# A change to a kernel

A Trainium2 kernel in Tile for eight cores. Each change is traced through the code before it is run; then its result is given, and at the end why.

## The inputs

From the reference program:

~~~python
kernel_name = 'mk_adj_preln_d2_adj_r2_8a7747'
~~~

The reference program's inputs, by name, type and shape, before any split over the cores:

~~~text
x: bfloat16 [1354, 128]
adj: bfloat16 [1354, 1354]
L0_gnn_weight: bfloat16 [128, 128]
L0_gnn_bias: bfloat16 [128]
L1_gnn_Wq: bfloat16 [1024, 128]
L1_gnn_Wk: bfloat16 [1024, 128]
L1_gnn_Wv: bfloat16 [1024, 128]
L1_gnn_Wo: bfloat16 [128, 1024]
~~~

## The kernel

This version passes the check below.

~~~python
import math
import concourse.bass as bass
from concourse import mybir, bass_isa
from concourse.masks import make_identity
BF = mybir.dt.bfloat16
F32 = mybir.dt.float32
AF = mybir.ActivationFunctionType
OP = mybir.AluOpType
AX = mybir.AxisListType
ET = mybir.EngineType
N = 1354
D = 128
H = 8
NT = 11
TAIL = N - 128 * (NT - 1)
HPC = 16
GPC = HPC * N
R = 170
GP = R * 128
QC = 452
AC = 339
ATMAX = 0.5 * math.log(1.996 / 0.004)
SCALE = D ** -0.5
QKMAX = 20.0
QKLIM = (QKMAX / SCALE) ** 2
SUMLO, SUMHI = math.exp(-5.0), math.exp(30.0)
def input_shard_spec():
    return {}
def tsz(t):
    return 128 if t < NT - 1 else TAIL
def kernel(tc, ins, outs):
    nc = tc.nc
    x, adj = ins["x"], ins["adj"]
    W, bias = ins["L0_gnn_weight"], ins["L0_gnn_bias"]
    Wo = ins["L1_gnn_Wo"]
    out = outs[0]
    V_, S_, P_, T_ = nc.vector, nc.scalar, nc.gpsimd, nc.tensor
    pid = nc.sync.partition_id()
    r0 = nc.sync.snap(pid * 169 + (pid // 4), min_val=0, max_val=1184)
    off = nc.sync.snap((pid % 4) * 32, min_val=0, max_val=96)
    off_p = (nc.gpsimd.partition_id() % 4) * 32
    off_a = (nc.scalar.partition_id() % 4) * 32
    import contextlib
    with contextlib.ExitStack() as es:
        cs = es.enter_context(tc.sbuf_pool(name="cs", bufs=1))
        ps = es.enter_context(tc.psum_pool(name="ps", bufs=2))
        dr = es.enter_context(tc.tile_pool(name="dr", bufs=1, space=bass.MemoryType.DRAM))
        es2 = contextlib.ExitStack()
        pr = es2.enter_context(tc.sbuf_pool(name="pr", bufs=1))
        def pS(dtype=F32):
            if dtype is F32:
                return ps.tile([128, 3, 512], F32, name="S", tag="S")
            return ps.tile([128, 3072], BF, name="Sb", tag="S")
        def pA(dtype=F32):
            if dtype is F32:
                return ps.tile([128, 512], F32, name="A", tag="A")
            return ps.tile([128, 1024], BF, name="Ab", tag="A")
        es.enter_context(tc.manual_schedule(engines={ET.PE, ET.Activation, ET.DVE, ET.Pool, ET.SP}))
        xo = cs.tile([128, 2, D], BF, name="xo")
        V_.memset(xo[:], 0.0)
        Ws = cs.tile([128, D], BF, name="Ws")
        nc.scalar.dma_start(out=Ws[:], in_=W[:, :])
        brow = cs.tile([128, D], BF, name="brow")
        nc.scalar.dma_start(out=brow[:], in_=bias[:].partition_broadcast(128))
        wraw = {}
        def load_w(nm, eng):
            w = pr.tile([128, H, D], BF, name="w" + nm)
            pat = "(h j) d -> j h d" if nm == "v" else "(j h) d -> j h d"
            eng.dma_start(out=w[:], in_=ins["L1_gnn_W" + nm][:, :].rearrange(pat, h=H))
            wraw[nm] = w
        load_w("k", nc.scalar)
        load_w("q", nc.scalar)
        S_.preload_act_table_set("natural_log_exp_and_others")
        nc.sync.dma_start(out=xo[:, 0, :], in_=x[bass.ds(r0, 128), :])
        nc.sync.dma_start(out=xo[0:42, 1, :], in_=x[bass.ds(r0 + 128, 42), :])
        ao = pr.tile([128, 2, N], BF, name="ao")
        nc.sync.dma_start(out=ao[:, 0, :], in_=adj[bass.ds(r0, 128), :])
        nc.sync.dma_start(out=ao[0:42, 1, :], in_=adj[bass.ds(r0 + 128, 42), :])
        ad = pr.tile([128, NT, N], BF, name="ad")
        for c0 in range(0, N, 384):
            c1 = min(c0 + 384, N)
            nc.sync.dma_start(out=ad[:, 0:10, c0:c1], in_=adj[0:1280, c0:c1].rearrange("(t p) m -> p t m", p=128))
            nc.sync.dma_start(out=ad[0:TAIL, 10, c0:c1], in_=adj[1280:N, c0:c1])
        ident = cs.tile([128, 128], BF, name="ident")
        make_identity(nc, ident[:])
        hp = cs.tile([128, 4], F32, name="hp")
        P_.memset(hp[:], 0.5)
        xt = cs.tile([128, 2, D + 2], BF, name="xt")
        P_.memset(xt[:], 0.0)
        sup = cs.tile([128, 2, D], F32, name="sup")
        P_.memset(sup[:], 0.0)
        lnb = cs.tile([128, 1], F32, name="lnb")
        P_.memset(lnb[:], -20.0 * math.log(2.0))
        eps = cs.tile([128, 1], F32, name="eps")
        P_.memset(eps[:], 1e-5)
        wo = cs.tile([128, 128, H], BF, name="wo")
        qT = cs.tile([128, HPC, QC], BF, name="qT")
        kT = cs.tile([128, HPC, N], BF, name="kT")
        E = cs.tile([128, NT, 3 * QC], BF, name="E")
        mcol = cs.tile([128, 1], F32, name="mcol")
        bnd = cs.tile([128, 8], F32, name="bnd")
        Vt = cs.tile([128, HPC, NT, 32], BF, name="Vt")
        P_.memset(E[:, :, N:], 1.0)
        P_.memset(qT[:, :, 450:452], 0.0)
        dq0 = {nm: dr.tile([H, 24 * 128], BF, name="d0" + nm) for nm in "qk"}
        dv0 = dr.tile([24 * 128, H], BF, name="dv0")
        dq = {nm: dr.tile([H, GP], BF, name="d" + nm) for nm in "qk"}
        dvn = dr.tile([GP, H], BF, name="dvn")
        dO = dr.tile([18, GP + 96], BF, name="dO")
        mrow = cs.tile([1, 4], F32, name="mrow")
        P_.memset(mrow[:], 0.0)
        P_.memset(mrow[:, 0:1], 1.0)
        P_.memset(mcol[:], 1.0)
        fill = cs.tile([18, 128], BF, name="fill")
        P_.memset(fill[:], 0.0)
        P_.memset(bnd[:], 0.0)
        dm = dr.tile([4, 1], F32, name="dm")
        nc.sync.dma_start(out=dm[:, :].rearrange("a b -> b a"), in_=mrow[:])
        nc.sync.dma_start(out=mcol[0:1, :], in_=dm[bass.ds(pid % 4, 1), :])
        nc.sync.dma_start(out=dO[:, 0:96], in_=fill[:, 0:96])
        nc.sync.dma_start(out=dO[:, 96 + GPC:GP + 96], in_=fill[:, 0:GP - GPC])
        def late_setup():
            P_.memset(Vt[:], 0.0)
            P_.memset(Vt[:, :, :, 8:9], 1.0)
        _c = [0]
        def col(n=2, dt=F32):
            _c[0] += 1
            return cs.tile([128, n], dt, name=f"c{_c[0]}")
        def div(o, a, b):
            q = col(a.shape[1])
            V_.reciprocal(q[:], b[:])
            V_.tensor_mul(o[:], a[:], q[:])
        blocks = ((0, 128), (128, R))
        junk = cs.tile([128, D], F32, name="junk")
        junk2 = cs.tile([128, D], F32, name="junk2")
        bn2, bnv, bt, b0, b1, bth, bf_, y2, y21, zc = [col(1) for _ in range(10)]
        V_.scalar_tensor_tensor(junk2[:], brow[:], 1.0, brow[:], OP.mult, OP.mult, accum_out=bn2[:])
        P_.tensor_tensor(bnv[:], bn2[:], hp[:, 0:1], OP.pow)
        P_.tensor_scalar_max(bnv[:], bnv[:], 1e-15)
        st = cs.tile([128, 2, 6], F32, name="st")
        mv = cs.tile([128, 2, 2], F32, name="mv")
        g = cs.tile([128, 2, D], BF, name="g")
        for b in range(2):
            V_.bn_stats(st[:, b, :], xo[:, b, :])
        for b in range(2):
            V_.bn_aggr(mv[:, b, :], st[:, b, :])
        for b in range(2):
            V_.tensor_scalar(g[:, b, :], xo[:, b, :], mv[:, b, 0:1], 0.0, OP.subtract, OP.max)
        ve, rve, sg, xn2, r, xn = [col() for _ in range(6)]
        V_.tensor_scalar_add(ve[:], mv[:, :, 1], 1e-5)
        V_.reciprocal(rve[:], ve[:])
        pW = pA(BF)
        T_.transpose(pW[:, 0:128], Ws[:], ident[:])
        WT = cs.tile([128, D], BF, name="WT")
        S_.activation(WT[:], pW[:, 0:128], AF.Copy)
        S_.activation(bt[:], bnv[:], AF.Exp, scale=-2.0)
        pg = pA(BF)
        for b in range(2):
            T_.transpose(pg[:, b * 128:b * 128 + 128], g[:, b, :], ident[:])
        gT = cs.tile([128, 256], BF, name="gT")
        V_.tensor_copy(gT[:], pg[:, 0:256])
        for b in range(2):
            S_.activation(junk[:], g[:, b, :], AF.Square, accum_out=sg[:, b:b + 1])
        Gp = pA()
        for b in range(2):
            T_.matmul(Gp[:, 160 * b:160 * b + 128], lhsT=gT[:, b * 128:b * 128 + 128], rhs=WT[:], start=True, stop=True)
        P_.tensor_tensor(r[:], rve[:], hp[:, 0:2], OP.pow)
        V_.tensor_mul(xn2[:], sg[:], rve[:])
        V_.tensor_scalar(b0[:], bt[:], -1.0, 1.0, OP.mult, OP.add)
        V_.tensor_scalar_add(b1[:], bt[:], 1.0)
        V_.tensor_scalar_max(xn2[:], xn2[:], 1e-30)
        P_.tensor_tensor(xn[:], xn2[:], hp[:, 0:2], OP.pow)
        gq = col()
        for b in range(2):
            S_.activation(junk[:], Gp[:, 160 * b:160 * b + 128], AF.Square, accum_out=gq[:, b:b + 1])
        div(bth, b0, b1)
        V_.tensor_scalar_min(bth[:], bth[:], 0.996)
        mxn2, mxn, imx, dh2, k0 = [col() for _ in range(5)]
        V_.tensor_mul(mxn2[:], gq[:], rve[:])
        V_.tensor_scalar_max(mxn2[:], mxn2[:], 1e-30)
        P_.tensor_tensor(mxn[:], mxn2[:], hp[:, 0:2], OP.pow)
        load_w("v", nc.gpsimd)
        div(bf_, bth, bnv)
        V_.tensor_mul(y2[:], bth[:], bth[:])
        hbr = cs.tile([128, D], F32, name="hbr")
        V_.tensor_scalar_mul(hbr[:], brow[:], bf_[:])
        V_.tensor_scalar_add(y21[:], y2[:], 1.0)
        aoT = pr.tile([128, 16, R], BF, name="aoT")
        ao_p = []
        def ao_flip(b):
            p = pS(BF)
            pv = p[:].rearrange("p (t c) -> p t c", c=256)
            kk = (128, 42)[b]
            for c in range(8):
                m0 = 169 * c + c // 4 + 128 * b
                T_.transpose(pv[0:kk, c, 0:128], ao[:, 0, m0:m0 + kk], ident[:])
                T_.transpose(pv[0:kk, c, 128:R], ao[0:42, 1, m0:m0 + kk], ident[0:42, 0:42])
            ao_p.append(pv)
        ao_flip(0)
        def artanh2(src, cap):
            nd, ln, o = col(4), col(4), col()
            V_.tensor_scalar(nd[:, 0:2], src, cap, 1.0, OP.min, OP.add)
            V_.tensor_scalar(nd[:, 2:4], src, cap, 1.0, OP.min, OP.subtract)
            V_.tensor_scalar_mul(nd[:, 2:4], nd[:, 2:4], -1.0)
            S_.activation(ln[:], nd[:], AF.Ln)
            V_.tensor_sub(o[:], ln[:, 0:2], ln[:, 2:4])
            return o
        at1 = artanh2(xn[:], 0.99999988)
        div(k0, at1, xn)
        s2, tt, t1, t0, al, k1 = [col() for _ in range(6)]
        V_.tensor_mul(s2[:], mxn[:], k0[:])
        S_.activation(tt[:], s2[:], AF.Exp, scale=-1.0)
        zb = cs.tile([128, 1], BF, name="zb")
        V_.scalar_tensor_tensor(junk2[:], WT[:], 1.0, hbr[:], OP.mult, OP.mult, accum_out=zc[:])
        V_.reciprocal(imx[:], mxn[:])
        V_.tensor_copy(zb[:], zc[:])
        for b in range(2):
            T_.matmul(Gp[:, 160 * b + 128:160 * b + 129], lhsT=gT[:, b * 128:b * 128 + 128], rhs=zb[:], start=True, stop=True,
                      skip_group_check=True)
        ao_flip(1)
        V_.tensor_scalar(t0[:], tt[:], -1.0, 1.0, OP.mult, OP.add)
        V_.tensor_scalar_add(t1[:], tt[:], 1.0)
        div(al, t0, t1)
        V_.tensor_scalar_min(al[:], al[:], 0.996)
        dsrc = Gp[:, 0:320].rearrange("p (b c) -> p b c", c=160)[:, :, 128]
        V_.scalar_tensor_tensor(dh2[:], dsrc, 2.0, r[:], OP.mult, OP.mult)
        V_.tensor_mul(k1[:], imx[:], dh2[:])
        xy2, x2, Ap, Q, q_, P1, u_, w_, den, rd, rd2, am = [col() for _ in range(12)]
        V_.tensor_mul(xy2[:], al[:], k1[:])
        V_.tensor_mul(x2[:], al[:], al[:])
        V_.tensor_mul(am[:], al[:], imx[:])
        V_.tensor_scalar_add(Ap[:], xy2[:], y21[:])
        V_.tensor_scalar(Q[:], x2[:], -1.0, 1.0, OP.mult, OP.add)
        V_.scalar_tensor_tensor(q_[:], x2[:], y2[:], xy2[:], OP.mult, OP.add)
        V_.tensor_mul(P1[:], Ap[:], al[:])
        V_.tensor_mul(u_[:], Ap[:], xy2[:])
        V_.tensor_scalar(den[:], q_[:], 1.0, 1e-15, OP.add, OP.max)
        V_.tensor_mul(P1[:], P1[:], P1[:])
        V_.scalar_tensor_tensor(w_[:], Q[:], y2[:], u_[:], OP.mult, OP.add)
        V_.reciprocal(rd[:], den[:])
        V_.tensor_mul(w_[:], w_[:], Q[:])
        V_.tensor_mul(rd2[:], rd[:], rd[:])
        h2, hn, ac, bc, ihn, ra = [col() for _ in range(6)]
        V_.tensor_add(h2[:], P1[:], w_[:])
        V_.tensor_mul(h2[:], h2[:], rd2[:])
        V_.tensor_scalar_max(h2[:], h2[:], 1e-30)
        def warm(n):
            p = pA()
            for _ in range(n):
                T_.matmul(p[:, 0:512], lhsT=ident[:], rhs=ao[:, 0, 0:512], start=True, stop=True)
        def e_step(t):
            m = tsz(t)
            p = pS(BF)
            for n in range(NT):
                k = tsz(n)
                T_.transpose(p[0:m, n * 128:n * 128 + k], ad[0:k, n, t * 128:t * 128 + m], ident[0:k, 0:k])
            S_.activation(E[0:m, t, 0:N], p[0:m, 0:N], AF.Exp, scale=2.0)
        S_.activation(aoT[:, 0:8, :], ao_p[0][:, 0:8, 0:R], AF.Copy)
        S_.activation(hn[:], h2[:], AF.Ln, scale=float(2.0 ** 40))
        S_.activation(hn[:], hn[:], AF.Exp, scale=0.5, bias=lnb[:])
        V_.tensor_mul(ac[:], Ap[:], am[:])
        V_.tensor_mul(rd2[:], r[:], rd[:])
        V_.tensor_mul(ac[:], ac[:], rd2[:])
        V_.tensor_mul(bc[:], Q[:], rd[:])
        V_.tensor_scalar_mul(ac[:], ac[:], 0.5)
        V_.tensor_scalar_mul(bc[:], bc[:], 0.5)
        at2_ = artanh2(hn[:], 0.996)
        e_step(0)
        V_.reciprocal(ihn[:], hn[:])
        V_.tensor_mul(ra[:], at2_[:], ihn[:])
        V_.tensor_mul(ac[:], ac[:], ra[:])
        V_.tensor_mul(xt[:, :, D], bc[:], ra[:])
        for b, (c0, c1) in enumerate(blocks):
            V_.tensor_scalar_mul(xt[0:c1 - c0, b, 0:D], Gp[0:c1 - c0, 160 * b:160 * b + 128], ac[0:c1 - c0, b:b + 1])
        xe = cs.tile([128, 8, 2 * (D + 2)], BF, name="xe")
        with tc.collective(replica_groups=[list(range(8))], shared_outs=[xe[:]], sems=1) as cc:
            (recv,) = cc.sems
            cc.remote_dma_broadcast_einops(xe[:], xt[:].rearrange("p b f -> p (b f)"), remote_sem=recv,
                                           repeat="R p f -> S p R f")
            nc.gpsimd.dma_start(out=wo[:], in_=Wo[:, :].rearrange("o (j h) -> o j h", h=H))
            cc.wait_inc(recv, 16, acquire=[xe[:]])
        wT = {}
        def flip(nm):
            w = pr.tile([128, H * 128], BF, name="wT" + nm)
            p = pA(BF)
            for h in range(H):
                T_.transpose(p[:, h * 128:h * 128 + 128], wraw[nm][:, h, :], ident[:])
            V_.tensor_copy(w[:], p[:])
            wT[nm] = w
        V_.tensor_copy(aoT[0:42, 8:16, :], ao_p[1][0:42, 0:8, 0:R])
        e_step(1)
        e_step(2)
        flip("k")
        flip("q")
        warm(4)
        sp = pA()
        xv = xe[:].rearrange("p c (b f) -> p c b f", b=2)
        for b, (c0, c1) in enumerate(blocks):
            i_ = 0
            for bb in range(2):
                for c in range(8):
                    kk = 128 if bb == 0 else (42 if c in (3, 7) else 41)
                    T_.matmul(sp[0:c1 - c0, 160 * b:160 * b + D + 1], lhsT=aoT[0:kk, 8 * bb + c, c0:c1],
                              rhs=xv[0:kk, c, bb, 0:D + 1], start=(i_ == 0), stop=(i_ == 15))
                    i_ += 1
        spc = col()
        for b, n_ in ((0, 128), (1, 42)):
            V_.tensor_copy(spc[0:n_, b:b + 1], sp[0:n_, 160 * b + D:160 * b + D + 1])
        for b, n_ in ((0, 128), (1, 42)):
            V_.scalar_tensor_tensor(sup[0:n_, b, :], hbr[0:n_, :], spc[0:n_, b:b + 1], sp[0:n_, 160 * b:160 * b + D],
                                    OP.mult, OP.add)
        s4, n4 = col(4), col(4)
        for b in range(2):
            S_.activation(junk[:], sup[:, b, :], AF.Square, accum_out=s4[:, b:b + 1])
        rsu = cs.tile([128, 2, D], F32, name="rsu")
        for b in range(2):
            V_.scalar_tensor_tensor(junk2[:], sup[:, b, :], 0.0, sup[:, b, :], OP.max, OP.mult, accum_out=s4[:, 2 + b:3 + b])
        V_.tensor_scalar_max(rsu[:], sup[:], 0.0)
        V_.tensor_scalar_max(s4[:], s4[:], 1e-30)
        P_.tensor_tensor(n4[:], s4[:], hp[:], OP.pow)
        late_setup()
        flip("v")
        e_step(3)
        warm(2)
        e_step(4)
        warm(2)
        f2, n2, c2, tq, u0, u1, i4 = [col() for _ in range(7)]
        V_.reciprocal(i4[:], n4[:, 0:2])
        V_.scalar_tensor_tensor(f2[:], n4[:, 0:2], ATMAX, i4[:], OP.min, OP.mult)
        V_.tensor_mul(n2[:], f2[:], n4[:, 2:4])
        V_.tensor_scalar_max(n2[:], n2[:], 1e-15)
        S_.activation(tq[:], n2[:], AF.Exp, scale=-2.0)
        e_step(5)
        warm(2)
        e_step(6)
        warm(2)
        V_.reciprocal(c2[:], n2[:])
        V_.tensor_mul(c2[:], c2[:], f2[:])
        V_.tensor_scalar(u0[:], tq[:], -1.0, 1.0, OP.mult, OP.add)
        V_.tensor_scalar_add(u1[:], tq[:], 1.0)
        div(u0, u0, u1)
        V_.scalar_tensor_tensor(c2[:], u0[:], 0.996, c2[:], OP.min, OP.mult)
        x1 = cs.tile([128, 2, D], F32, name="x1")
        for b in range(2):
            V_.scalar_tensor_tensor(x1[:, b, :], rsu[:, b, :], c2[:, b:b + 1], xo[:, b, :], OP.mult, OP.add)
        x1m = cs.tile([128, 2, D], F32, name="x1m")
        st2 = cs.tile([128, 2, 6], F32, name="st2")
        mv2 = cs.tile([128, 2, 2], F32, name="mv2")
        h1 = cs.tile([128, 2, D], BF, name="h1")
        rst = col(2)
        for b in range(2):
            V_.bn_stats(st2[:, b, :], x1[:, b, :])
        for b in range(2):
            V_.bn_aggr(mv2[:, b, :], st2[:, b, :])
        S_.activation(rst[:], mv2[:, :, 1], AF.Ln, bias=eps[:])
        S_.activation(rst[:], rst[:], AF.Exp, scale=-0.5)
        e_step(7)
        for b in range(2):
            V_.tensor_scalar(h1[:, b, :], x1[:, b, :], mv2[:, b, 0:1], rst[:, b:b + 1], OP.subtract, OP.mult)
        h1T = cs.tile([128, R], BF, name="h1T")
        warm(2)
        p = pA(BF)
        T_.transpose(p[:, 0:128], h1[:, 0, :], ident[:])
        T_.transpose(p[:, 128:R], h1[0:42, 1, :], ident[0:42, 0:42])
        V_.tensor_scalar_max(h1T[:], p[:, 0:R], 0.0)
        gsq = []
        def qkv(nm, b, split):
            c0, c1 = blocks[b]
            n_ = c1 - c0
            sb = pr.tile([128, H, 128], BF, name="qkvsb", bufs=6)
            dst = sb[0:n_, :, :].rearrange("p a b -> p (a b)")
            if split:
                pp = pS()
                ph = [pp[0:n_, 0, :], pp[0:n_, 1, :]]
            else:
                ph = [pA()[0:n_, :], pA()[0:n_, :]]
            for hf in range(2):
                T_.matmul(ph[hf], lhsT=h1T[:, c0:c1], rhs=wT[nm][:, hf * 512:hf * 512 + 512], start=True, stop=True)
            for hf in range(2):
                if split and hf == 0:
                    S_.activation(dst[:, 0:512], ph[0], AF.Copy)
                else:
                    V_.tensor_copy(dst[:, hf * 512:hf * 512 + 512], ph[hf])
            return nm, b, sb, n_, dst
        def put0(nm, sb, eng):
            if nm == "v":
                eng.dma_start(out=dv0[:, :].rearrange("(r j) h -> r (j h)", j=128), in_=sb[0:24].rearrange("r h j -> r (h j)"))
            else:
                eng.dma_start(out=dq0[nm][:, :].rearrange("h (r j) -> r h j", j=128), in_=sb[0:24])
        def put(nm, b, sb, n_, dst):
            c0, c1 = blocks[b]
            if nm == "v":
                nc.sync.dma_start(out=dvn[c0 * 128:c1 * 128, :].rearrange("(r j) h -> r (j h)", j=128), in_=dst)
                return
            nc.sync.dma_start(out=dq[nm][:, :].rearrange("h (r j) -> r h j", j=128)[c0:c1], in_=sb[0:n_])
            sqt = cs.tile([128, H, 128], BF, name="sqt", bufs=4)
            P_.tensor_mul(sqt[0:n_], sb[0:n_], sb[0:n_])
            gsq.append((n_, sqt))
        def load_heads(nm, d0, d1, eng):
            src = dq0 if d1 <= 2 else dq
            n_ = d1 - d0
            o_ = off if eng is nc.sync else off_a
            hv = src[nm][:, bass.ds(o_ + d0 * N, n_ * N)].rearrange("h (D n) -> h D n", n=N)
            for gi in range(3):
                if nm == "k":
                    eng.dma_start(out=kT[32 * gi:32 * gi + H, d0:d1, :], in_=hv)
                else:
                    w_ = QC if gi < 2 else 450
                    eng.dma_start(out=qT[32 * gi:32 * gi + H, d0:d1, 0:w_], in_=hv[:, :, gi * QC:gi * QC + w_])
        def load_v(hd, eng=nc.sync, o_=off):
            for t0_, n_ in ((0, 1280), (1280, TAIL)):
                src = (dv0 if hd < 2 else dvn)[bass.ds(o_ + (hd * N + t0_), n_), :]
                if t0_ == 0:
                    eng.dma_start(out=Vt[:, hd, 0:10, 0:H], in_=src.rearrange("(t m) h -> m t h", m=128))
                else:
                    eng.dma_start(out=Vt[0:TAIL, hd, 10, 0:H], in_=src)
        ka = qkv("k", 0, True)
        put0("k", ka[2], nc.sync)
        qa = qkv("q", 0, True)
        put0("q", qa[2], nc.scalar)
        va = qkv("v", 0, False)
        e_step(8)
        put0("v", va[2], nc.scalar)
        load_heads("k", 0, 2, nc.sync)
        load_heads("q", 0, 2, nc.sync)
        kb_ = qkv("k", 1, False)
        e_step(9)
        qb_ = qkv("q", 1, False)
        e_step(10)
        vb_ = qkv("v", 1, False)
        load_v(0)
        load_v(1)
        for it in (ka, kb_, qa, qb_, va, vb_):
            put(*it)
        load_heads("k", 2, 16, nc.sync)
        load_heads("q", 2, 16, nc.sync)
        P_.tensor_scalar_mul(x1m[:, 0, :], x1[:, 0, :], mcol[:])
        woT = cs.tile([128, H, D], BF, name="woT")
        def flip_wo():
            p = pA(BF)
            for h in range(H):
                T_.transpose(p[:, h * 128:h * 128 + 128], wo[:, :, h], ident[:])
            V_.tensor_copy(woT[:].rearrange("p a b -> p (a b)"), p[:])
        rsel = cs.tile([128, 1], F32, name="rsel")
        P_.memset(rsel[:], 0.0)
        for c in range(4):
            P_.affine_select(out=rsel[:], in_=rsel[:], pattern=[[0, 1]], compare_op=OP.not_equal, fill=1.0,
                             base=-(32 * c + 8), channel_multiplier=1)
        flag = cs.tile([1, 1], mybir.dt.int32, name="flag")
        def bound_qk(i):
            n_, sqt = gsq[i]
            p = pA()
            for h in range(H):
                T_.matmul(p[0:n_, 0:128], lhsT=ident[0:n_, 0:n_], rhs=sqt[0:n_, h, :], start=(h == 0), stop=(h == H - 1))
            V_.reduce_max(bnd[0:n_, i:i + 1], p[0:n_, 0:128], axis=AX.X)
        def bound_sum(ot):
            V_.reduce_max(bnd[:, 4:5], ot[:], axis=AX.X)
            V_.tensor_reduce(bnd[:, 5:6], ot[:], axis=AX.X, op=OP.min)
            V_.tensor_scalar(bnd[:, 4:5], bnd[:, 4:5], SUMHI, rsel[:], OP.is_gt, OP.mult)
            V_.tensor_scalar(bnd[:, 5:6], bnd[:, 5:6], SUMLO, rsel[:], OP.is_lt, OP.mult)
        def bound_flag():
            bal = cs.tile([128, 8], F32, name="bal")
            P_.partition_all_reduce(bal[:], bnd[:], channels=128, reduce_op=bass_isa.ReduceOp.max)
            yield
            b3 = cs.tile([1, 4], F32, name="b3")
            V_.tensor_tensor(b3[:, 0:1], bal[0:1, 0:1], bal[0:1, 2:3], OP.max)
            V_.tensor_tensor(b3[:, 1:2], bal[0:1, 1:2], bal[0:1, 3:4], OP.max)
            V_.tensor_mul(b3[:, 0:1], b3[:, 0:1], b3[:, 1:2])
            V_.tensor_single_scalar(b3[:, 0:1], b3[:, 0:1], QKLIM, OP.is_ge)
            V_.tensor_tensor(b3[:, 1:2], bal[0:1, 4:5], bal[0:1, 5:6], OP.max)
            V_.tensor_tensor(flag[:], b3[:, 0:1], b3[:, 1:2], OP.max)
            yield
        es2.close()
        wk = es.enter_context(tc.sbuf_pool(name="wk", bufs=3, reuse_waits="tile"))
        fl = {}
        dvh = dr.tile([H, N], BF, name="dvh")
        def slow_path():
            for hd in range(HPC):
                hb = hd * N
                nc.sync.dma_start(out=dvh[:, :].rearrange("h m -> m h"), in_=dvn[bass.ds(off + hb, N), :],
                                  allow_slow_non_contiguous=True)
                kh = [wk.tile([128, N], BF, name=f"fk{h}", bufs=1) for h in range(H)]
                share = ["oi0", "oi1", "oT0", "oT1", "ev0", "ev1", "fv6", "fv7"]
                vh = [wk.tile([128, N], BF, name=f"fv{h}", tag=share[h], bufs=1) for h in range(H)]
                for h in range(H):
                    nc.sync.dma_start(out=kh[h][:], in_=dq["k"][h, bass.ds(off + hb, N)].partition_broadcast(128))
                    nc.sync.dma_start(out=vh[h][:], in_=dvh[h, :].partition_broadcast(128))
                for n in range(NT):
                    k = tsz(n)
                    qb = wk.tile([128, H], BF, name="fqb", bufs=1)
                    nc.sync.dma_start(out=qb[0:k], in_=dq["q"][:, bass.ds(off + hb + n * 128, k)].rearrange("h n -> n h"),
                                      allow_slow_non_contiguous=True)
                    qf = wk.tile([128, H], F32, name="fqf", bufs=1)
                    V_.tensor_copy(qf[0:k], qb[0:k])
                    ar = wk.tile([128, N], BF, name="far", tag="pe", bufs=3)
                    nc.sync.dma_start(out=ar[0:k], in_=adj[n * 128:n * 128 + k, :])
                    sc = wk.tile([128, N], F32, name="fsc", bufs=1)
                    V_.tensor_scalar_mul(sc[0:k], ar[0:k], 2.0 / SCALE)
                    for h in range(H):
                        V_.scalar_tensor_tensor(sc[0:k], kh[h][0:k], qf[0:k, h:h + 1], sc[0:k], OP.mult, OP.add)
                    mx = wk.tile([128, 1], F32, name="fmx", bufs=1)
                    V_.reduce_max(mx[0:k], sc[0:k], axis=AX.X)
                    V_.tensor_scalar_mul(mx[0:k], mx[0:k], -SCALE)
                    pb = wk.tile([128, N], BF, name="fpb", tag="pe", bufs=3)
                    S_.activation(pb[0:k], sc[0:k], AF.Exp, scale=SCALE, bias=mx[0:k])
                    of = wk.tile([128, 9], F32, name="fof", bufs=1)
                    for h in range(H):
                        V_.scalar_tensor_tensor(sc[0:k], pb[0:k], 1.0, vh[h][0:k], OP.mult, OP.mult,
                                                accum_out=of[0:k, h:h + 1])
                    V_.reduce_sum(of[0:k, 8:9], pb[0:k], axis=AX.X)
                    ob = wk.tile([128, 9], BF, name="fob", bufs=1)
                    V_.tensor_copy(ob[0:k], of[0:k])
                    nc.sync.dma_start(out=dO[9:18, hb + 96 + n * 128:hb + 96 + n * 128 + k].rearrange("e n -> n e"), in_=ob[0:k],
                                      allow_slow_non_contiguous=True)
        def guard():
            f = nc.values_load(flag[:], engines=[ET.DVE, ET.Activation, ET.SP], min_val=0, max_val=1)
            with tc.If(f > 0, preferred_fallthrough_block=False):
                slow_path()
        every = {}
        badd = wk.tile([64, 8, D], BF, name="badd", bufs=1)
        P_.memset(badd[:], 0.0)
        base = [out[0:676, :].rearrange("(c r) d -> r c d", r=169),
                out[677:1353, :].rearrange("(c r) d -> r c d", r=169)]
        def project(b):
            n_ = 128 if b == 0 else 42
            fs = nc.sync.value_load(flag[:], min_val=0, max_val=1)
            dv = dO[bass.ds(fs * 9, 9), bass.ds(96 - off, GP)].rearrange("e (r j) -> r e j", j=128)
            oi = wk.tile([128, 9, 128], BF, name=f"oi{b}", bufs=1)
            if b == 0:
                nc.sync.dma_start(out=oi[:], in_=dv[0:128])
            else:
                nc.sync.dma_start(out=oi[0:42], in_=dv[128:170])
            yield
            p = pA(BF)
            T_.transpose(p[:, 0:n_], oi[0:n_, 8, :], ident[0:n_, 0:n_])
            rc = wk.tile([128, 128], F32, name=f"rc{b}", bufs=1)
            V_.tensor_scalar_max(rc[:, 0:n_], p[:, 0:n_], 1e-36)
            V_.reciprocal(rc[:, 0:n_], rc[:, 0:n_])
            yield
            p = pA(BF)
            for h in range(H):
                T_.transpose(p[:, h * 128:h * 128 + n_], oi[0:n_, h, :], ident[0:n_, 0:n_])
            oT = wk.tile([128, H, 128], BF, name=f"oT{b}", bufs=1)
            V_.tensor_mul(oT[:, :, 0:n_], p[:].rearrange("p (h r) -> p h r", h=H)[:, :, 0:n_],
                          rc[:, 0:n_].unsqueeze(1).to_broadcast([128, H, n_]))
            yield
            p = pA()
            for h in range(H):
                T_.matmul(p[0:n_, 0:D], lhsT=oT[:, h, 0:n_], rhs=woT[:, h, :], start=(h == 0), stop=(h == H - 1))
            ys = wk.tile([128, D], BF, name=f"ys{b}", bufs=1)
            if b == 1:
                P_.memset(ys[:], 0.0)
            V_.tensor_add(ys[0:n_], p[0:n_, 0:D], x1m[:, 0, :] if b == 0 else x1[0:n_, 1, :])
            ev = wk.tile([128, 8, D], BF, name=f"ev{b}", bufs=1)
            with tc.collective(replica_groups=[list(range(8))], shared_outs=[ev[:]], sems=1) as cc:
                (recv,) = cc.sems
                cc.remote_dma_broadcast_einops(ev[:], ys[:], remote_sem=recv, repeat="R p f -> S p R f")
                cc.wait_inc(recv, 16, acquire=[ev[:]])
            every[b] = ev
            if b == 0:
                for hf in range(2):
                    nc.sync.dma_start(out=base[hf][1:128], in_=ev[1:128, 4 * hf:4 * hf + 4, :])
                    nc.sync.dma_start(out=base[hf][0:1, 0:1], in_=ev[0:1, 4 * hf:4 * hf + 1, :])
                    nc.gpsimd.dma_start(out=badd[41:42, 4 * hf:4 * hf + 3, :], in_=ev[0:1, 4 * hf + 1:4 * hf + 4, :])
            else:
                o1 = wk.tile([42, 8, D], BF, name="o1", bufs=1)
                V_.tensor_add(o1[:], ev[0:42], badd[0:42])
                for hf, eng in ((0, nc.sync), (1, nc.scalar)):
                    b0 = 1 + 677 * hf
                    eng.dma_start(out=out[b0:b0 + 676, :].rearrange("(c r) d -> r c d", r=169)[127:169],
                                  in_=o1[:, 4 * hf:4 * hf + 4, :])
            yield
        units = [(hd, t) for hd in range(HPC) for t in range(NT)]
        ptile, acc = {}, {}
        def av(i):
            hd, t = units[i]
            m = tsz(t)
            if t == 0:
                acc[hd] = pA()
            a = acc[hd]
            pt = ptile.pop(i)
            for c in range(4):
                T_.matmul(a[32 * c:32 * c + 32, 0:AC], lhsT=Vt[0:m, hd, t, :], rhs=pt[0:m, AC * c:AC * c + AC],
                          start=(t == 0), stop=(t == NT - 1), skip_group_check=True, tile_position=(0, 32 * c))
            if t == NT - 1:
                ot = wk.tile([128, AC], BF, name="ot", bufs=3)
                V_.tensor_copy(ot[:], a[:, 0:AC])
                if hd == 0:
                    bound_sum(ot)
                for c in range(4):
                    ln = AC if c < 3 else N - 3 * AC
                    i0 = 96 + N * hd + AC * c
                    (nc.sync, nc.scalar if hd == HPC - 1 else nc.sync)[c % 2].dma_start(out=dO[0:9, i0:i0 + ln], in_=ot[32 * c:32 * c + 9, 0:ln])
                acc.pop(hd)
        if True:
            LAG = 2
            g0 = project(0)
            step = lambda: next(g0)
            nop = lambda: None
            bf = bound_flag()
            pj = [step, nop, nop, step, step, nop, step]
            for i, (hd, t) in enumerate(units):
                m = tsz(t)
                s = pS()
                for gi in range(3):
                    T_.matmul(s[0:m, gi, 0:QC], lhsT=kT[32 * gi:32 * gi + H, hd, t * 128:t * 128 + m],
                              rhs=qT[32 * gi:32 * gi + H, hd, :], start=True, stop=True, tile_position=(32 * gi, 0))
                pe = wk.tile([128, 3 * QC], BF, name="pe", bufs=3)
                S_.activation(pe[0:m].rearrange("p (a b) -> p a b", b=QC), s[0:m, :, 0:QC], AF.Exp, scale=SCALE)
                pt = wk.tile([128, 3 * QC], BF, name="pt", bufs=4)
                V_.tensor_mul(pt[0:m], pe[0:m], E[0:m, t, :])
                ptile[i] = pt
                if t == 0 and hd + 2 < HPC:
                    load_v(hd + 2)
                if t == 6 and 2 <= hd < 6:
                    bound_qk(hd - 2)
                if t == 6 and hd in (6, 7):
                    next(bf)
                if t == 6 and hd == 8:
                    guard()
                if t == 6 and hd == 9:
                    flip_wo()
                if i >= LAG:
                    av(i - LAG)
                if i >= 13 * NT + 4 and pj:
                    pj.pop(0)()
            for i in range(len(units) - LAG, len(units)):
                av(i)
        for _ in project(1):
            pass
~~~

## The check

Each version is built for the chip and then run in the instruction-level simulator with its race detector on. The run must end, and the outputs must be finite and agree with the reference within bounds. A version can fail by a data race, a semaphore race, a deadlock, NaN or inf, wrong values, a read of memory that it has not written, or a refusal by the build. The simulator fills memory that was never written with NaN and refuses most reads of bytes that still belong to an earlier tile. Tile gives a tile its slot at its first write; tiles of one tag take their slots in the order in which the code first writes them, while other ready work may be reordered; a deadlock over slots is found when the kernel is built.

## Change 1, to the kernel above

~~~diff
--- before.py
+++ after.py
@@ -436,11 +436,11 @@
         load_heads("q", 2, 16, nc.sync)
         P_.tensor_scalar_mul(x1m[:, 0, :], x1[:, 0, :], mcol[:])
         woT = cs.tile([128, H, D], BF, name="woT")
-        def flip_wo():
+        def flip_wo(h0):
             p = pA(BF)
-            for h in range(H):
-                T_.transpose(p[:, h * 128:h * 128 + 128], wo[:, :, h], ident[:])
-            V_.tensor_copy(woT[:].rearrange("p a b -> p (a b)"), p[:])
+            for h in range(h0, h0 + 4):
+                T_.transpose(p[:, (h - h0) * 128:(h - h0) * 128 + 128], wo[:, :, h], ident[:])
+            V_.tensor_copy(woT[:, h0:h0 + 4, :].rearrange("p a b -> p (a b)"), p[:, 0:512])
         rsel = cs.tile([128, 1], F32, name="rsel")
         P_.memset(rsel[:], 0.0)
         for c in range(4):
@@ -452,6 +452,8 @@
             p = pA()
             for h in range(H):
                 T_.matmul(p[0:n_, 0:128], lhsT=ident[0:n_, 0:n_], rhs=sqt[0:n_, h, :], start=(h == 0), stop=(h == H - 1))
+                if h == 3:
+                    yield
             V_.reduce_max(bnd[0:n_, i:i + 1], p[0:n_, 0:128], axis=AX.X)
         def bound_sum(ot):
             V_.reduce_max(bnd[:, 4:5], ot[:], axis=AX.X)
@@ -537,16 +539,19 @@
             V_.tensor_scalar_max(rc[:, 0:n_], p[:, 0:n_], 1e-36)
             V_.reciprocal(rc[:, 0:n_], rc[:, 0:n_])
             yield
-            p = pA(BF)
-            for h in range(H):
-                T_.transpose(p[:, h * 128:h * 128 + n_], oi[0:n_, h, :], ident[0:n_, 0:n_])
             oT = wk.tile([128, H, 128], BF, name=f"oT{b}", bufs=1)
-            V_.tensor_mul(oT[:, :, 0:n_], p[:].rearrange("p (h r) -> p h r", h=H)[:, :, 0:n_],
-                          rc[:, 0:n_].unsqueeze(1).to_broadcast([128, H, n_]))
-            yield
+            for h0 in (0, 4):
+                p = pA(BF)
+                for h in range(h0, h0 + 4):
+                    T_.transpose(p[:, (h - h0) * 128:(h - h0) * 128 + n_], oi[0:n_, h, :], ident[0:n_, 0:n_])
+                V_.tensor_mul(oT[:, h0:h0 + 4, 0:n_], p[:, 0:512].rearrange("p (h r) -> p h r", h=4)[:, :, 0:n_],
+                              rc[:, 0:n_].unsqueeze(1).to_broadcast([128, 4, n_]))
+                yield
             p = pA()
             for h in range(H):
                 T_.matmul(p[0:n_, 0:D], lhsT=oT[:, h, 0:n_], rhs=woT[:, h, :], start=(h == 0), stop=(h == H - 1))
+                if h == 3:
+                    yield
             ys = wk.tile([128, D], BF, name=f"ys{b}", bufs=1)
             if b == 1:
                 P_.memset(ys[:], 0.0)
@@ -593,12 +598,19 @@
                     (nc.sync, nc.scalar if hd == HPC - 1 else nc.sync)[c % 2].dma_start(out=dO[0:9, i0:i0 + ln], in_=ot[32 * c:32 * c + 9, 0:ln])
                 acc.pop(hd)
         if True:
-            LAG = 2
+            LAG = 3
             g0 = project(0)
-            step = lambda: next(g0)
-            nop = lambda: None
             bf = bound_flag()
-            pj = [step, nop, nop, step, step, nop, step]
+            todo = {}
+            for k_ in range(4):
+                gq_ = bound_qk(k_)
+                todo[2 + k_, 4] = todo[2 + k_, 6] = lambda gq_=gq_: next(gq_, 0)
+            todo[6, 6] = todo[7, 6] = lambda: next(bf)
+            todo[8, 6] = guard
+            todo[9, 4] = lambda: flip_wo(0)
+            todo[9, 6] = lambda: flip_wo(4)
+            for key in ((13, 3), (13, 6), (13, 8), (14, 1), (14, 4), (14, 6)):
+                todo[key] = lambda: next(g0)
             for i, (hd, t) in enumerate(units):
                 m = tsz(t)
                 s = pS()
@@ -607,23 +619,15 @@
                               rhs=qT[32 * gi:32 * gi + H, hd, :], start=True, stop=True, tile_position=(32 * gi, 0))
                 pe = wk.tile([128, 3 * QC], BF, name="pe", bufs=3)
                 S_.activation(pe[0:m].rearrange("p (a b) -> p a b", b=QC), s[0:m, :, 0:QC], AF.Exp, scale=SCALE)
-                pt = wk.tile([128, 3 * QC], BF, name="pt", bufs=4)
+                pt = wk.tile([128, 3 * QC], BF, name="pt", bufs=5)
                 V_.tensor_mul(pt[0:m], pe[0:m], E[0:m, t, :])
                 ptile[i] = pt
                 if t == 0 and hd + 2 < HPC:
                     load_v(hd + 2)
-                if t == 6 and 2 <= hd < 6:
-                    bound_qk(hd - 2)
-                if t == 6 and hd in (6, 7):
-                    next(bf)
-                if t == 6 and hd == 8:
-                    guard()
-                if t == 6 and hd == 9:
-                    flip_wo()
+                if (hd, t) in todo:
+                    todo[hd, t]()
                 if i >= LAG:
                     av(i - LAG)
-                if i >= 13 * NT + 4 and pj:
-                    pj.pop(0)()
             for i in range(len(units) - LAG, len(units)):
                 av(i)
         for _ in project(1):
~~~

### Trace

1. The diff, hunk by hunk.
- `flip_wo(h0)`: eight transposes and one copy become two calls of four, each with its own tag "A" tile and half of `woT`.
- `bound_qk`: becomes a generator that yields after h=3 with `p` open.
- `project`: the `oT` fill is split into two tag "A" tiles of four heads. A yield is added at h=3 of the output matmul.
- `LAG` 2 to 3. `pj` is replaced by the dictionary `todo`, keyed on (hd, t).
- The loop: `pt` bufs 4 to 5, and `todo` is called before `av(i - LAG)`.

2. `flip_wo`. For h0=4, h=4..7 gives columns 0,128,256,384 of a 1024-wide bf16 tile, which is one 2 KiB bank. The copy reads `p[:, 0:512]`, exactly the columns written, and writes `woT[:, 4:8, :]`, 512 elements, contiguous. h0=0 fills `woT[:, 0:4, :]`. The calls sit at (9,4) and (9,6), and the first reader is the matmul at (14,4). All of `woT` is written before it is read.

3. Do the generators get the right number of `next` calls? `bound_qk(k_)`: the first call runs h=0..3 and yields; the second runs h=4..7 and `reduce_max`, then ends, which `next(gq_, 0)` absorbs. `lambda gq_=gq_` binds each generator separately. Keys are (2..5, 4) and (2..5, 6), so all four run twice. `bound_flag` has two yields and is called at (6,6) and (7,6). Its `partition_all_reduce` at (6,6) follows the last `bnd` column, written at (5,6); columns 4 and 5 come from `bound_sum` on head 0, now at (1,2). `flag` is written at (7,6), ahead of `guard` at (8,6).

4. `project(0)` yields: after the `oi` DMA, after `rc`, after each half of `oT` (two), at h=3, and at the end: six. The keys (13,3), (13,6), (13,8), (14,1), (14,4), (14,6) are six. The sixth runs h=4..7, `ys`, the collective and the output DMAs. The generator stops at its last yield, so no StopIteration arises. `project(1)` is driven by a for loop and takes every yield.

5. Does the `oi` read at (13,3) still follow every dO write that it needs? It reads 128·128 = 16384 columns from `96 - off`. With off=0 the last needed element is 16383 past 96; 12·1354 = 16248, so head 12 is needed and head 13 (from 17602) is not. Unit (12,10) is i=142; its `av` runs at loop index 145, which is 13·11+2 = (13,2). That iteration traces the four head-12 DMAs, and (13,3) comes one iteration later. The read is traced after the writes, so Tile's dependency covers it. The margin is a single iteration, but on the right side. Larger `off` needs less of head 12.

6. PSUM tag "A" has two slots. Tag S takes 2·3 banks and A takes 2·1, all eight. With LAG=3, `acc[hd]` is first written at (hd,3) and last at (hd+1,2), where `ot` is copied. Trips by hand:
- hd=2: `acc[1]` is copied out at (2,2), `acc[2]` is written at (2,3), and `p` of `bound_qk` at (2,4) takes the other slot and holds it until (2,6). The next A tile is `acc[3]` at (3,3).
- hd=9: `acc[9]`, then `flip_wo` tiles at (9,4) and (9,6), each released by its DVE copy.
- hd=13: `acc[13]` at (13,3), `p` at (13,6), (13,8) and (14,1), one at a time beside `acc[13]`.
- hd=14: `acc[13]` is copied at (14,2), `acc[14]` starts at (14,3), and `p` is open from (14,4) to (14,6).
Never more than two are live.

7. Does a fixed rotation of the slots break this? At (13,8) rotation would demand the slot of `acc[13]`, still open. The language takes slots from a free pool, so the released slot of the (13,6) tile serves. No slot cycle is closed: the readers that free each `p` are DVE instructions traced at the same step, waiting only on earlier PE work.

8. Open accumulation groups. `bound_qk` now leaves h=0..3 summed while QK and `av` matmuls run, with `start=True` among them. The Trainium skill's PSUM page says that `first_mm` clears the bits of the one 2 KiB bank and quadrants it writes. QK writes S banks, and `acc[hd]` sits in the other A bank, so the partial sum keeps its bits. The same holds for `p` at (14,4): `acc[14]` started at (14,3), in another bank. `acc` itself starts four column tiles in four quadrants, unchanged.

9. `pt` lifetime. At loop i, tiles i-3, i-2, i-1 and i are alive when `pt` i is written, because `av(i-3)` comes later in the iteration. Four are live and bufs=5 holds them, with one spare. The drain `range(len(units) - LAG, len(units))` covers 173, 174, 175, so every unit gets its `av`, and `ptile.pop` finds each.

10. Space, since `pt` grows by 2712 bytes. In `cs`: kT 43328, E 29832, qT 14464, Vt 11264, sqt 8192, xe 4160, wo and woT 4096, the rest about 12600, some 127900. In `wk`: fk 21664, the eight shared tags 21664, pe 8136, fsc 5416, pt 13560, badd and o1 4096, ot about 2112, the others about 1750, some 78400. The sum is about 206300 against about 208 KiB. It fits with over 6 KB left. `pr` is closed before `wk` opens.

11. `oT` halves. `p[:, 0:512]` viewed as (h=4, r=128), sliced to `0:n_`, reads just the columns that the four transposes wrote, 42 of each 128 for b=1. `rc` broadcasts as [128, 4, n_]. Only one DVE operand is in PSUM. The h=0..3 matmuls at (14,4) read `oT[:, 0:4]` from (13,8), and the others read the half from (14,1).

12. Queues and the collective. The DMAs from `base` follow the collective on the sync queue and may delay the head-14 dO writes traced at (15,2); those wait on nothing that needs them sooner, and `load_v` ended at hd=13. The order of the two collectives is the same on all eight cores. `guard` at (8,6) opens with `acc[8]` and pending `pt` tiles alive, but the slow path uses no PSUM and no `pt` tag; `pe` of (8,6) is already consumed by `tensor_mul`.

13. Weighing. No fault has been found. The riskiest new accesses are the `oi` read at (13,3), closed by `av` of unit 142 at (13,2), and the groups held open across other matmuls, closed by the per-bank zero region. What remains is the group check, whose rules no printed line shows. The forecast is a pass.

Verdict before the run: it passes the check (chance of passing: 90 in 100).

### Result

The version passed the check.

## Why change 1 passed

A near version produced NaN or inf:

~~~text
concourse.bass_interp.WorkerFailure: Worker process crashed during simulation: 1 (exit code 1), 2 (exit code 1), 3 (exit code 1), 4 (exit code 1), 5 (exit code 1), 6 (exit code 1), 7 (exit code 1), 8 (exit code 1)
Worker 1 raised bass_rust.NonfiniteError: dO_168 has 1224 nan elements, 0.830078125%
(The other workers' errors are in this exception's `raised`, and on stderr.)
~~~

From that version to this one:

~~~diff
--- before.py
+++ after.py
@@ -610,5 +610,5 @@
             todo[9, 4] = lambda: flip_wo(0)
             todo[9, 6] = lambda: flip_wo(4)
-            for key in ((13, 2), (13, 5), (13, 7), (13, 9), (14, 2), (14, 4)):
+            for key in ((13, 3), (13, 6), (13, 8), (14, 1), (14, 4), (14, 6)):
                 todo[key] = lambda: next(g0)
             for i, (hd, t) in enumerate(units):
~~~

The weakest place is the first `next(g0)`, which reads `dO[bass.ds(fs * 9, 9), bass.ds(96 - off, GP)]` rows 0 to 127, that is 16384 columns. Head 12 begins 16248 columns past the 96-column fill. A core with `off` 0 therefore needs its first 136 columns, and with `off` 32, 64 or 96 the first 104, 72 or 40.

With `LAG = 3`, head 12 is written out by `av(142)` in iteration 145, which is (13, 2). In that iteration `todo[hd, t]()` stands above `av(i - LAG)`. The deciding rule comes from the code and the language: a read depends only on writes traced before it. The key (13, 3) traces the read one iteration after those writes.

The near version set all six keys earlier, but only the first call reads `dO`. Its first key was (13, 2), so the read was traced just above the four writes. 9 rows of 136 columns are 1224 elements, and 1224 of 9·16384 is 0.830078125%, both exactly as the message gives for `dO_168`. The named worker thus likely has `off` 0. All eight workers crashed, as the nonzero counts for every `off` predict.

In the kernel before the change `LAG = 2` put these writes at (13, 1), and `pj` began at (13, 4).

On a chip. No chip run of this version is shown, and a pass in the simulator leaves that open.

The trace in hindsight. The forecast was right. Step 5 decided it: columns 16248 to 16383 belong to head 12, `av` of unit 142 runs at (13, 2), and the read is traced at (13, 3). Its "margin is a single iteration" is what the near version shows, since the first key one iteration earlier left 1224 NaN elements. No step that the verdict rests on is false. Step 7's "traced at the same step" does not hold for the `p` of `bound_qk` or of the output matmul, whose DVE readers are traced two units after `p` is opened, as step 6 says. Step 13's open doubt, a check on groups held open across yields, is settled for the checker: the version built and ran. Step 7 rested on the free-pool account of slots, and no slot deadlock was reported.

To carry over. When a lag grows or a hand-placed schedule is rekeyed, recompute the iteration in which the last needed DRAM write is traced, and compare it with the first read, including which call comes first inside a shared iteration.
